# A change to a kernel

A Trainium2 kernel in raw Bass. Each change is traced through the code before it is run; then its result is given, and at the end why.

## The inputs

The reference program's inputs, by name, type and shape:

~~~text
x: float32 [6250, 256]
src: int32 [100000]
dst: int32 [100000]
edge_weight: float32 [100000]
L0_gnn_W: float32 [256, 256]
L0_gnn_b: float32 [256]
L0_mix_Wq: float32 [256, 256]
L0_mix_Wkv: float32 [512, 256]
L0_mix_Wproj: float32 [256, 256]
L0_mix_bproj: float32 [256]
L0_ffn_Wg: float32 [8, 256]
L0_ffn_bg: float32 [8]
L0_ffn_W1: float32 [8, 1024, 256]
L0_ffn_b1: float32 [8, 1024]
L0_ffn_W2: float32 [8, 256, 1024]
L0_ffn_b2: float32 [8, 256]
~~~

## The kernel

This version passes the check below. Parts that the changes do not touch are left out, as marked.

~~~python
import numpy as np
import concourse.bass as bass
from concourse import mybir
from contextlib import ExitStack
F32, F16, I32, U32, U16 = (mybir.dt.float32, mybir.dt.float16, mybir.dt.int32, mybir.dt.uint32, mybir.dt.uint16)
ALU = mybir.AluOpType
ACT = mybir.ActivationFunctionType
AX = mybir.AxisListType
P = 128
N, D = 6250, 256
NT = -(-N // P)
TAIL = N - (NT - 1) * P
NP = NT * P
E = 100000
EF = E // P
EC = EF + 1
ER = E - EF * P
ETM = (E + NT * (P - 1)) // P
UG, HG, QG = 12, 6, 4
ET = -(-ETM // (2 * UG)) * 2 * UG
W = 3
US = 17
assert EC % (2 * US) == 0
NE, H, TOP = 8, 1024, 2
MT = (TOP * N + NE * (P - 1)) // P
HB = H // P
DH = D // P
# ... lines 28 to 30 left out
MISC = 3924
CH = DH * NE * H // 1024
class Arena:
    def __init__(self, t, cols):
        self.t, self.at, self.cols = t, 0, cols
    def take(self, n, dt=F32):
        words = n if dt in (F32, I32, U32) else -(-n // 2)
        words += words % 2
        a = self.t[:, self.at:self.at + words]
        self.at += words
        assert self.at <= self.cols, (self.at, self.cols)
        return (a if dt == F32 else a.bitcast(dt))[:, 0:n]
class Core:
    pass
def matrix(a, n, m):
    return a.rearrange("p (n m) -> p n m", n=n, m=m)
# ... lines 47 to 50 left out
        self.before = self.n + self.k
# ... lines 52 to 55 left out
    def add(self, ins):
        self.k += 1
        ins.then_inc(self.sem, 1)
    def sync(self):
        self.e.wait_ge(self.sem, self.n + self.k)
    def link(self, ins):
        self.add(ins)
        self.sync()
def build(nc, A, out, stage=9):
    ctx = ExitStack()
    with ctx:
        c = Core()
        c.sem = lambda name: ctx.enter_context(nc.semaphore(name))
        sb = lambda name, n, dt=F32: ctx.enter_context(nc.sbuf_tensor(name, [P, n], dt))
        c.acc = sb("acc", NT * D)
        c.big = sb("big", 4 * 8192)
        c.rec = sb("rec", ET * W, I32)
        c.pos = sb("pos", ET, I32)
        c.misc = sb("misc", MISC)
        k = Arena(sb("consts", 424), 424)
        c.ident = k.take(P)
        c.ident16 = k.take(P, F16)
        c.before = k.take(P, F16)
        c.column = k.take(P)
        c.idx = [k.take(UG, I32) for _ in range(2)]
        c.spare = k.take(8)
        c.valid = k.take(1)
        c.scale = k.take(2)
        c.descale = k.take(2)
        ps = ctx.enter_context(nc.psum_tensor("ps", [P, 8 * 512], F32))
        c.bank = [ps[:, 512 * i:512 * i + 512] for i in range(8)]
        c.wide = [ps[:, 1024 * i:1024 * i + 1024] for i in range(4)]
        wide16 = c.big[:, :].bitcast(F16)
        c.w1 = [wide16[:, part * 16384:(part + 1) * 16384] for part in range(2)]
        c.w2 = wide16[:, 32768:65536]
        c.w2_parts = c.w2.rearrange("p (n a d) -> p n a d", a=2, d=D)
        c.acc3 = matrix(c.acc[:, :], NT, D)
        dram = lambda name, shape, dt=F32: nc.dram_tensor(name, shape, dt).ap()
        c.rec_d = dram("rec_d", (P * ET, W), I32)
# ... lines 95 to 101 stand in the diff
        if stage >= 3:
            graph(nc, c)
        if stage >= 4:
            route(nc, c, A)
            experts(nc, c, A)
            combine(nc, c, A, out)
        else:
            dump(nc, c, out, stage)
def dump(nc, c, out, stage):
    s = c.sem("dump")
    with nc.Block() as block:
        @block.sync
        def _(e):
            if stage == 1:
                e.dma_start(out[0:512, :].rearrange("(p a) d -> p (a d)", p=P)[:, 0:782], c.pos[:, 0:782].bitcast(F32)).then_inc(s, 16)
                e.wait_ge(s, 16)
            else:
                e.dma_start(out[0:(NT - 1) * P, :].rearrange("(t p) d -> p t d", p=P), c.acc3[:, 0:NT - 1, :]).then_inc(s, 16)
                e.wait_ge(s, 16)
                e.dma_start(out[(NT - 1) * P:N, :], c.acc3[0:TAIL, NT - 1, :]).then_inc(s, 16)
                e.wait_ge(s, 32)
def rank(nc, c, A):
    big, acc = Arena(c.big, 32768), Arena(c.acc, NT * D)
# ... lines 125 to 131 left out
    ones, upto, base = (acc.take(EC) for _ in range(3))
# ... lines 133 to 135 left out
    number = big.take(64)
# ... lines 137 to 145 left out
    s_load, s_out = (c.sem("rank_" + n) for n in ("load", "out"))
    s_preset, s_blank, s_k, s_hot, s_cnt, s_til, s_sta, s_end, s_row, s_base, s_pre, s_pos, s_rec, s_c, s_g, s_blkrow = (
        c.sem("rank_" + n) for n in ("preset", "blank", "consts", "hot", "counts", "tiles", "starts",
# ... lines 149 to 151 left out
    one = lambda a: a.rearrange("p (a t) -> p a t", a=1)
# ... lines 153 to 164 left out
    with nc.Block() as block:
        @block.sync
        def _(e):
            for t, a in inputs:
                e.dma_start(t[:, 0:EF], a[0:EF * P].rearrange("(p t) -> p t", p=P)).then_inc(s_load, 16)
            e.wait_ge(s_preset, 3)
            for t, a in inputs:
                e.dma_start(t[0:ER, EF:EC], a[EF * P:E].rearrange("(p t) -> p t", t=1)).then_inc(s_load, 16)
            e.wait_ge(s_blank, 2)
            e.dma_start(c.rec_d.rearrange("(p t) w -> p (t w)", p=P), blanks.rearrange("p t w -> p (t w)")).then_inc(s_out, 16)
            e.wait_ge(s_blkrow, 1)
            e.dma_start(c.blk_d, blk_row[0:1, :]).then_inc(s_out, 16)
            e.wait_ge(s_out, 32)
        @block.gpsimd
        def _(e):
            g = Chain(e, s_g)
            iota = lambda t, n: g.add(e.iota(t, pattern=[[1, n]], base=0, channel_multiplier=0,
                                             allow_small_or_imprecise_dtypes=True))
            select = lambda t, op, base, pattern, by: e.affine_select(
                out=t, in_=t, compare_op=op, fill=0.0, base=base, pattern=pattern, channel_multiplier=by).then_inc(s_k, 1)
# ... lines 185 to 202 left out
        def _(e):
            v = Chain(e, s_c)
            e.memset(src[:, EF:EC], NP + P).then_inc(s_preset, 1)
# ... lines 206 to 213 left out
            e.tensor_copy(c.ident16, c.ident).then_inc(s_k, 1)
            e.tensor_copy(c.before, before_f).then_inc(s_k, 1)
            e.tensor_scalar(pick256, pick1, 256.0, None, ALU.mult).then_inc(s_k, 1)
# ... lines 217 to 219 left out
            with e.Fori(0, NT // 7) as i:
                for u in range(7):
                    b = i * 7 + u
                    e.tensor_scalar(onehot[:, bass.ds(b, 1), :], one(blk16), number[:, bass.ds(b, 1)], None,
                                    ALU.is_equal).then_inc(s_hot, 1)
# ... lines 225 to 244 left out
            e.tensor_scalar(blk_row[0:1, :], row[0:1, 0:ET], float(D), None, ALU.mult).then_inc(s_blkrow, 1)
# ... lines 246 to 253 left out
        def _(e):
# ... lines 255 to 273 left out
            places(e, 0, 0, False)
            places(e, 1, 1, False)
            with e.Fori(1, (NT - 1) // 2) as i:
                for u in range(2):
                    places(e, i * 2 + u, u, True)
            places(e, NT - 1, 0, True)
class Step:
    def __init__(self, j, u, more=True):
        self.j, self.u, self.more, self.i = j, u, more, j * 2 + u
        self.zero = isinstance(j, int) and j == u == 0
        self.fresh = isinstance(j, int) and j == 0
# ... lines 285 to 290 stand in the diff
    assert steps % 2
    body(Step(0, 0))
    body(Step(0, 1))
    with e.Fori(1, steps // 2) as j:
        if chain:
            chain.enter(j - 1, 2 * per)
        for u in range(2):
            body(Step(j, u))
    if chain:
        chain.leave(steps // 2 - 1)
    body(Step(steps // 2, 0, False))
def carry(e, g, spare):
    g.sync()
    g.add(e.tensor_tensor(spare[:, 4:6], spare[:, 0:2], spare[:, 2:4], ALU.add))
def stats(e, v, c, st, mean, var, s_var):
# ... lines 306 to 317 left out
    e.scalar_tensor_tensor(out=var, in0=st[:, :, 0], scalar=1.0 / D, in1=var, op0=ALU.mult, op1=ALU.add).then_inc(s_var, 1)
def mix(nc, c, A):
    big, misc = Arena(c.big, 32768), Arena(c.misc, MISC)
# ... lines 321 to 328 left out
    xT = [matrix(big.take(D), DH, P) for _ in range(2)]
    low, ex = big.take(2 * D), big.take(2 * D)
# ... lines 331 to 335 left out
    bias, ones, zeros = big.take(D), big.take(P), big.take(D + 4)
    valid = c.valid
    most = big.take(6)
    most2, clamp, s_f, both = (big.take(4) for _ in range(4))
# ... lines 340 to 343 left out
    big.at = 24576
    raw = big.take(8192)
    to = [misc.take(US, I32) for _ in range(2)]
    what = [misc.take(US * W, I32) for _ in range(2)]
    spare = c.spare
    part = [misc.take(1024) for _ in range(2)]
    S = lambda name: c.sem("mix_" + name)
    s_x, s_x0, s_w, s_raw, s_red, s_v, s_g, s_std = map(S, (
        "x", "x0", "weights", "raw", "reduced", "vector", "gpsimd", "std"))
    s_sc = [S("scatter0"), S("scatter1")]
    s_xn, s_tr, s_xt, s_qk, s_vz, s_low, s_ex, s_kf, s_vo, s_zo, s_ctx = map(S, (
# ... lines 355 to 373 left out
    def norm(e, s):
        if not s.fresh:
            e.wait_ge(s_tr, s.i - 1)
        e.tensor_scalar(xn[s.u], c.acc3[:, bass.ds(s.i, 1), :], mean[:, bass.ds(s.i, 1)], rstd[:, bass.ds(s.i, 1)],
                        ALU.subtract, ALU.mult).then_inc(s_xn, 1)
    def features(e, s):
# ... lines 380 to 382 left out
        e.tensor_scalar(low, qk_ps[s.u], 0.0, None, ALU.min).then_inc(s_low, 1)
# ... lines 384 to 388 left out
        e.scalar_tensor_tensor(out=qT[:, :, bass.ds(s.i * P, P)], in0=matrix(qk_ps[s.u][:, 0:D], DH, P), scalar=0.0,
                               in1=matrix(ex[:, 0:D], DH, P), op0=ALU.max, op1=ALU.add).then_inc(s_kf, 1)
# ... lines 391 to 394 left out
    def xt_copy(e, s):
# ... lines 396 to 398 left out
        e.copy(xT[s.u], matrix(tr_ps[s.u][:, 0:D], DH, P)).then_inc(s_xt, 1)
    def copies(e, s):
        if s.more:
            xt_copy(e, s.next())
        e.wait_ge(s_low, s.i + 1)
        if not s.zero:
            e.wait_ge(s_kf, s.i)
        e.activation(ex, low, ACT.Exp).then_inc(s_ex, 1)
# ... lines 407 to 412 left out
        e.copy(vo[s.u][:, :, 0:P], matrix(vz_ps[s.u][:, 0:D], DH, P)).then_inc(s_vo, 1)
        if not s.fresh:
            e.wait_ge(s_zs[s.u], 16 * s.j)
        e.copy(zo[s.u], vz_ps[s.u][:, D:2 * D]).then_inc(s_zo, 1)
    def turn(e, s):
        e.wait_ge(s_xn, s.i + 1)
        if not s.fresh:
            e.wait_ge(s_xt, s.i - 1)
# ... lines 421 to 423 left out
    def project(e, s):
        if s.more:
            turn(e, s.next())
        e.wait_ge(s_xt, s.i + 1)
# ... lines 428 to 464 left out
    with nc.Block() as block:
        @block.sync
        def _(e):
# ... lines 468 to 482 left out
            def store(s):
                e.wait_ge(s_zo, s.i + 1)
                e.dma_start(c.z_d[bass.ds(s.i * P, P), :], zo[s.u]).then_inc(s_zs[s.u], 16)
# ... lines 486 to 489 left out
            for layer, name in enumerate(("w1T", "w2T")):
                def load(k, u):
                    e.dma_start(part[u], flat[name][:, bass.ds(k * 1024, 1024)]).then_inc(s_part[u], 16)
# ... lines 493 to 502 left out
        def _(e):
# ... lines 504 to 507 left out
            e.affine_select(out=valid, in_=valid, compare_op=ALU.is_gt, fill=0.0, base=TAIL,
                            pattern=[[0, 1]], channel_multiplier=-1).then_inc(s_k, 1)
            rec = matrix(c.rec[:, 0:EC * W], EC, W)
            def scatter(j, first, tail=False):
                for u in range(2):
                    if not first:
                        e.wait_ge(s_sc[u], 16 * US * j)
                    at = (j * 2 + u) * US
                    g.add(e.tensor_copy(to[u], c.pos[:, bass.ds(at, US)]))
                    g.add(e.tensor_copy(matrix(what[u], US, W), rec[:, bass.ds(at, US), :]))
                    carry(e, g, spare)
                    for n in range(US):
                        k = ER if tail and u == 1 and n == US - 1 else P
                        e.indirect_dma_start(out=c.rec_d, out_offset=bass.IndirectOffsetOnAxis(ap=to[u][0:k, n:n + 1], axis=0),
                                             in_=what[u][0:k, n * W:n * W + W], in_offset=None).then_inc(s_sc[u], 16)
# ... lines 523 to 532 left out
        def _(e):
# ... lines 534 to 583 left out
            e.tensor_scalar(both[0:2, 2:4], c.ident[0:2, 0:2], s_f[0:2, 1:2], None, ALU.mult).then_inc(s_mr, 1)
# ... lines 585 to 590 left out
            def low_part(layer, j, u):
                k = j * 2 + u
                e.wait_ge(s_hi, CH * layer + k + 1)
                e.scalar_tensor_tensor(out=pieces(layer, 1, k), in0=shaped(layer, part[u]), scalar=c.scale[:, layer:layer + 1],
                                       in1=pieces(layer, 0, k), op0=ALU.mult, op1=ALU.subtract).then_inc(s_lo, 1)
# ... lines 596 to 600 left out
        def _(e):
            e.wait_ge(s_var, 1)
            e.activation(std, var, ACT.Sqrt).then_inc(s_std, 1)
            xt_copy(e, Step(0, 0))
            e.wait_ge(s_k, 1)
            e.wait_ge(s_ones, 4)
            paired(e, NT, lambda s: copies(e, s))
            e.wait_ge(s_scale, 1)
            for layer in range(2):
                with e.Fori(0, CH // 2) as j:
                    for u in range(2):
                        k = j * 2 + u
                        e.wait_ge(s_part[u], 16 * (CH // 2 * layer + j + 1))
                        e.activation(pieces(layer, 0, k), shaped(layer, part[u]), ACT.Copy,
                                     scale=c.scale[:, layer:layer + 1]).then_inc(s_hi, 1)
        @block.tensor
        def _(e):
            e.wait_ge(s_w, 16 * 7)
            e.wait_ge(s_ones, 4)
            e.matmul(ctx_ps, zeros[:, 0:P], matrix(zeros[:, 0:DH * (P + 1)], DH, P + 1), start=True, stop=False)
            turn(e, Step(0, 0))
            paired(e, NT, lambda s: project(e, s))
            context_sum(e, Step(NT // 2, 0))
            e.matmul(ctx_ps, zeros[:, 0:P], matrix(zeros[:, 0:DH * (P + 1)], DH, P + 1), start=False, stop=True).then_inc(s_ctx, 1)
            e.wait_ge(s_bd, 1)
            e.wait_ge(s_zo, NT)
            attend(e, Step(0, 0))
            paired(e, NT, lambda s: out_proj(e, s))
            e.wait_ge(s_bmax, 1)
            e.transpose(c.bank[7][0:2, 0:P], most2, c.ident).then_inc(s_mt, 1)
            e.wait_ge(s_mr, 1)
            e.matmul(c.bank[7][:, 256:260], ones[0:2, :], both[0:2, :], start=True, stop=True).then_inc(s_mb, 1)
def graph(nc, c):
    misc = Arena(c.misc, MISC)
    rows = [misc.take(D) for _ in range(UG)]
# ... lines 636 to 639 left out
    S = lambda name: c.sem("graph_" + name)
    s_rec, s_near, s_idx, s_blk, s_g = map(S, ("rec", "near", "idx", "blk", "gpsimd"))
    s_row, s_mm, s_add = ([S(f"{name}{k}") for k in range(UG)] for name in ("row", "mm", "add"))
    s_hot = S("hot")
    idx, spare = c.idx, c.spare
    with nc.Block() as block:
        @block.sync
        def _(e):
            e.dma_start(c.rec[:, :], c.rec_d.rearrange("(p t) w -> p (t w)", p=P)).then_inc(s_rec, 16)
            e.dma_start(c.pos[0:1, :], c.blk_d).then_inc(s_blk, 16)
        def fetch(e, q, u):
            part = slice(u * UG, (u + 1) * UG) if isinstance(q, int) else bass.ds(q * UG, UG)
            e.copy(idx[u], rec[:, part, 0]).then_inc(s_idx, 1)
            e.copy(near[u], rec_f[:, part, 1:3]).then_inc(s_near, 1)
        @block.scalar
        def _(e):
            e.wait_ge(s_rec, 16)
            fetch(e, 0, 0)
            fetch(e, 1, 1)
            with e.Fori(1, turns // 2) as j:
                for u in range(2):
                    q = j * 2 + u
                    e.wait_ge(s_mm[UG - 1], q - 1)
                    fetch(e, q, u)
        def gather(e, g, q, u):
            for k in range(UG):
                if k % QG == 0:
                    if k == 0:
                        e.wait_ge(s_idx, q + 1)
                    if not (isinstance(q, int) and q == 0):
                        e.wait_ge(s_mm[k + QG - 1], q)
                    carry(e, g, spare)
                e.indirect_dma_start(out=rows[k], out_offset=None, in_=c.z_d,
                                     in_offset=bass.IndirectOffsetOnAxis(ap=idx[u][:, k:k + 1], axis=0)).then_inc(s_row[k], 16)
        @block.gpsimd
        def _(e):
            g = Chain(e, s_g)
            gather(e, g, 0, 0)
            gather(e, g, 1, 1)
            with e.Fori(1, turns // 2) as j:
                g.enter(j - 1, 2 * UG // QG)
                for u in range(2):
                    gather(e, g, j * 2 + u, u)
            g.leave(turns // 2 - 1)
        def one_hot(e, u, k):
            e.tensor_scalar(hot[k % HG], c.column, near[u][:, k, 0:1], near[u][:, k, 1:2],
                            ALU.is_equal, ALU.mult).then_inc(s_hot, 1)
        @block.vector
        def _(e):
# ... lines 689 to 692 left out
            def turn(q, u, more=True):
                _, starts = nc.values_load_multi_w_load_instructions(
                    c.pos[0:1, bass.ds(q * UG, UG)], engines=[mybir.EngineType.DVE], min_val=0, max_val=(NT - 1) * D)
                for k in range(UG):
# ... lines 697 to 709 left out
                    e.tensor_tensor(rows_of, rows_of, c.bank[k % HG][:, 0:D], ALU.add).then_inc(s_add[k], 1)
# ... lines 711 to 718 left out
        def _(e):
            with e.Fori(0, turns) as q:
                for k in range(UG):
                    e.wait_ge(s_hot, q * UG + k + 1)
                    e.wait_ge(s_row[k], 16 * (q + 1))
                    e.matmul(c.bank[k % HG][:, 0:D], hot[k % HG], rows[k], start=True, stop=True).then_inc(s_mm[k], 1)
def route(nc, c, A):
    misc, more, pos = Arena(c.misc, MISC), Arena(c.rec, ET * W), Arena(c.pos, ET)
    more.t = c.rec[:, :].bitcast(F32)
    pos.t = c.pos[:, :].bitcast(F32)
    c.prob = [pos.take(NT) for _ in range(TOP)]
# ... lines 730 to 735 stand in the diff
    scores = matrix(more.take(NT * NE), NT, NE)
    shared = more.at
    wg = matrix(more.take(DH * NE), DH, NE)
    bg, ones = more.take(NE), more.take(P)
    xn = [misc.take(D) for _ in range(2)]
    xT = [matrix(misc.take(D), DH, P) for _ in range(2)]
    tok = [misc.take(2 * D, F16) for _ in range(2)]
    S = lambda name: c.sem("route_" + name)
    s_w, s_v, s_var, s_std, s_ones, s_xn, s_tr, s_xt, s_gate, s_hi, s_lo = map(S, (
        "weights", "vector", "var", "std", "ones", "xn", "tr", "xt", "gate", "hi", "lo"))
    s_score = S("score")
    s_st = [S("store0"), S("store1")]
    def score(e, s):
        e.wait_ge(s_gate, s.i + 1)
        e.copy(scores[:, bass.ds(s.i, 1), :], g_ps[s.u][:, 0:NE].rearrange("p (a t) -> p a t", a=1)).then_inc(s_score, 1)
    tr_ps, g_ps = [c.bank[4], c.bank[5]], [c.bank[0], c.bank[1]]
    def norm(e, s):
# ... lines 753 to 755 left out
        e.tensor_scalar(xn[s.u], c.acc3[:, bass.ds(s.i, 1), :], mean[:, bass.ds(s.i, 1)], rstd[:, bass.ds(s.i, 1)],
                        ALU.subtract, ALU.mult).then_inc(s_xn, 1)
    def turn(e, s):
        e.wait_ge(s_xn, s.i + 1)
        if not s.fresh:
            e.wait_ge(s_xt, s.i - 1)
# ... lines 762 to 764 left out
    def gate(e, s):
        if s.more:
            turn(e, s.next())
        e.wait_ge(s_xt, s.i + 1)
# ... lines 769 to 773 left out
    with nc.Block() as block:
        @block.sync
        def _(e):
            e.dma_start(wg, A["gate_wT"]).then_inc(s_w, 16)
            e.dma_start(bg[0:1, :], A["gate_b"]).then_inc(s_w, 16)
            def store(s):
                e.wait_ge(s_lo, s.i + 1)
                e.dma_start(c.tok_d[bass.ds(s.i * P, P), :], tok[s.u]).then_inc(s_st[s.u], 16)
            paired(e, NT, store)
            e.wait_ge(s_st[0], 16 * (NT // 2 + 1))
            e.wait_ge(s_st[1], 16 * (NT // 2))
        @block.vector
        def _(e):
            v = Chain(e, s_v)
            e.memset(ones, 1.0).then_inc(s_ones, 1)
            stats(e, v, c, st, mean, var, s_var)
            e.wait_ge(s_std, 1)
            v.link(e.reciprocal(rstd, std))
            norm(e, Step(0, 0))
            def split(s):
                if s.more:
                    norm(e, s.next())
                e.wait_ge(s_hi, s.i + 1)
                e.tensor_tensor(tok[s.u][:, D:2 * D], xn[s.u], tok[s.u][:, 0:D], ALU.subtract).then_inc(s_lo, 1)
            paired(e, NT, split)
        @block.scalar
        def _(e):
            e.wait_ge(s_var, 1)
            e.activation(std, var, ACT.Sqrt).then_inc(s_std, 1)
            def copies(s):
                e.wait_ge(s_tr, s.i + 1)
                if not s.fresh:
                    e.wait_ge(s_gate, s.i - 1)
                e.copy(xT[s.u], matrix(tr_ps[s.u][:, 0:D], DH, P)).then_inc(s_xt, 1)
                if not s.fresh:
                    e.wait_ge(s_st[s.u], 16 * s.j)
                e.copy(tok[s.u][:, 0:D], xn[s.u]).then_inc(s_hi, 1)
                if not s.zero:
                    score(e, s.prev())
            paired(e, NT, copies)
            score(e, Step(NT // 2, 0))
        @block.tensor
        def _(e):
            e.wait_ge(s_w, 32)
            e.wait_ge(s_ones, 1)
            turn(e, Step(0, 0))
            paired(e, NT, lambda s: gate(e, s))
    misc.at = 0
    more.at = shared
    share = c.share
# ... lines 824 to 826 left out
    slots, after = matrix(misc.take(NE * NT), NE, NT), matrix(misc.take(NE * NT), NE, NT)
# ... lines 828 to 830 left out
    last_e, past, tiles, ends, shift = (misc.take(NE) for _ in range(5))
# ... lines 832 to 843 left out
    with nc.Block() as block:
        @block.vector
        def _(e):
# ... lines 847 to 893 left out
            v.link(e.memset(c.experts, 0))
            v.add(e.tensor_copy(c.experts[:, 1:, 0], order[:, 1:MT - 1:2]))
            v.add(e.tensor_copy(c.experts[:, :, 1], order[:, 0:MT:2]))
            v.add(e.tensor_copy(c.experts[:, 0:MT // 2, 2], order[:, 1:MT:2]))
        @block.scalar
        def _(e):
            e.wait_ge(s_gap, 1)
            e.activation(ex, gap, ACT.Exp).then_inc(s_ex, 1)
        @block.tensor
        def _(e):
            e.wait_ge(s_mask, 1)
# ... lines 905 to 912 stand in the diff
    hot_tile = [matrix(misc.take(7 * MT), 7, MT) for _ in range(2)]
    who = c.bank[2][:, 0:MT]
    s_n, s_c3, s_rows = map(S, ("number", "chain3", "rows"))
    s_used = [S("used0"), S("used1")]
# ... lines 917 to 929 stand in the diff
                v.link(e.tensor_copy(flat(tile_f[k]), part))
            def hots(g, first=False):
                some = lambda a: a[:, bass.ds(g, 1), :].rearrange("p a (t b) -> p (a t) b", b=1)
                for k in range(TOP):
                    if not first:
                        e.wait_ge(s_used[k], g)
                    v.add(e.tensor_tensor(hot_row[k], c.column.rearrange("p (a t) -> p a t", a=1).to_broadcast([P, 7, P]),
# ... lines 937 to 943 stand in the diff
                hots(g)
# ... lines 945 to 951 stand in the diff
                for k in range(TOP):
                    e.wait_ge(s_rows, g * TOP + k + 1)
                    for n in range(7):
                        l = e.matmul(who, hot_row[k][:, n, :], hot_tile[k][:, n, :], start=start and k == n == 0,
                                     stop=stop and k == TOP - 1 and n == 6)
                    l.then_inc(s_used[k], 1)
            sums(0, start=True)
            with e.Fori(1, NT // 7 - 1) as g:
                sums(g)
            sums(NT // 7 - 1, stop=True)
def experts(nc, c, A):
    misc, more = Arena(c.misc, MISC), Arena(c.rec, ET * W)
    more.t = c.rec[:, :].bitcast(F32)
    xs = [misc.take(2 * D, F16) for _ in range(2)]
    xT = [matrix(misc.take(2 * D, F16), 2 * DH, P) for _ in range(2)]
    y, y2 = ([misc.take(D) for _ in range(2)] for _ in range(2))
    bias = misc.take(H, F16)
    select = misc.take(NE * P, F16)
    more.at = NT * NE
    at_high = more.at
    high, low = ([matrix(more.take(H, F16), HB, P) for _ in range(2)] for _ in range(2))
    bias_f = more.t[:, at_high:at_high + H]
    S = lambda name: c.sem("experts_" + name)
    s_y2 = S("y2")
# ... lines 976 to 988 stand in the diff
            e.wait_ge(s_xt, s.i - 1)
# ... lines 990 to 1021 stand in the diff
            if not s.fresh and n == 0:
                e.wait_ge(s_out, s.i - 1)
            part = slice(n * half, (n + 1) * half)
            e.activation(high[s.u][:, part, :], h_ps[s.u][:, part, :], ACT.Relu).then_inc(s_high, 1)
    def result(e, s):
        e.wait_ge(s_out, s.i + 1)
        if not s.fresh:
            e.wait_ge(s_ys[s.u], 16 * s.j)
        e.activation(y2[s.u], y_ps[s.u][:, D:2 * D], ACT.Copy, scale=c.descale[:, 1:2]).then_inc(s_y2, 1)
    def total(e, s):
        e.wait_ge(s_y2, s.i + 1)
        e.scalar_tensor_tensor(out=y[s.u], in0=y_ps[s.u][:, 0:D], scalar=c.descale[:, 1:2], in1=y2[s.u],
                               op0=ALU.mult, op1=ALU.add).then_inc(s_y, 1)
    with nc.Block() as block:
        @block.sync
        def _(e):
# ... lines 1038 to 1049 stand in the diff
            e.wait_ge(s_sel, 1)
            for n, base in enumerate((0, -32)):
                e.affine_select(out=matrix(select, NE, P), in_=matrix(select, NE, P), compare_op=ALU.not_equal, fill=1.0,
                                base=base, pattern=[[-1, NE], [0, P]], channel_multiplier=1).then_inc(s_sel, 1)
                e.wait_ge(s_sel, n + 2)
            g = Chain(e, s_g)
# ... lines 1056 to 1066 stand in the diff
            e.wait_ge(s_b0, 2)
            e.activation(bias[0:NE, :], bias_f[0:NE, :], ACT.Copy, scale=c.scale[0:NE, 0:1]).then_inc(s_bh, 1)
            e.activation(bias[32:32 + NE, :], bias_f[32:32 + NE, :], ACT.Copy, scale=c.scale[32:32 + NE, 0:1]).then_inc(s_bh, 1)
            def step(s):
                e.wait_ge(s_tr, s.i + 1)
                if not s.fresh:
                    e.wait_ge(s_h, 2 * s.i - 2)
                e.copy(xT[s.u], tr_ps[s.u]).then_inc(s_xt, 1)
                if not s.zero:
                    relu(e, s.prev())
                    if not s.first2:
                        result(e, s.prev().prev())
# ... lines 1079 to 1083 left out
        def _(e):
            e.memset(bias_f, 0.0).then_inc(s_b0, 1)
            e.memset(bias, 0.0).then_inc(s_b0, 1)
            e.wait_ge(s_bh, 2)
            e.scalar_tensor_tensor(out=bias[32:32 + NE, :], in0=bias_f[32:32 + NE, :], scalar=c.scale[32:32 + NE, 0:1],
                                   in1=bias[32:32 + NE, :], op0=ALU.mult, op1=ALU.subtract).then_inc(s_bias, 1)
            def rest(s):
                for n in range(2):
                    e.wait_ge(s_high, 2 * s.i + 1 + n)
                    if not s.fresh and n == 0:
                        e.wait_ge(s_out, s.i - 1)
                    part = slice(n * half, (n + 1) * half)
                    e.scalar_tensor_tensor(out=low[s.u][:, part, :], in0=h_ps[s.u][:, part, :], scalar=0.0,
                                           in1=high[s.u][:, part, :], op0=ALU.max, op1=ALU.subtract).then_inc(s_low, 1)
# ... lines 1098 to 1100 left out
            total(e, Step(MT // 2 - 1, 1))
            total(e, Step(MT // 2, 0))
        @block.tensor
        def _(e):
            e.wait_ge(s_bias, 1)
            e.wait_ge(s_sel, 3)
            turn(e, Step(0, 0))
            known = {}
            def step(s):
                if s.u == 0:
                    _, x = nc.values_load_multi_w_load_instructions(
                        c.experts[0:1, bass.ds(s.j, 1), 0:3], engines=[mybir.EngineType.PE], min_val=0, max_val=NE - 1)
# ... lines 1113 to 1201 stand in the diff
    import numpy as _np
    import concourse.bacc as _bacc
    from concourse import mybir as _mybir
    from concourse.bass_utils import run_bass_kernel_spmd as _run
    a = {k.replace("L0_", ""): _np.asarray(v) for k, v in inputs.items()}
    rows = lambda w: w.reshape(DH, P, -1).transpose(1, 0, 2)
    lay = {"x": a["x"], "src": a["src"], "dst": a["dst"], "edge_weight": a["edge_weight"],
           "gnn_wT": rows(a["gnn_W"].T), "gnn_b": a["gnn_b"].reshape(1, D),
           "q_wT": rows(a["mix_Wq"].T), "kv_wT": rows(a["mix_Wkv"].T),
           "proj_wT": rows(a["mix_Wproj"].T), "proj_b": a["mix_bproj"].reshape(1, D),
           "gate_wT": rows(a["ffn_Wg"].T), "gate_b": a["ffn_bg"].reshape(1, NE),
           "w1T": a["ffn_W1"].transpose(2, 0, 1).reshape(DH, P, NE * H).transpose(1, 0, 2),
# ... lines 1214 to 1226 left out
~~~

## The check

Each version is built for the chip and then run in the instruction-level simulator with its race detector on. The run must end, and the outputs must be finite and agree with the reference within bounds. A version can fail by a data race, a semaphore race, a deadlock, NaN or inf, wrong values, a read of memory that it has not written, or a refusal by the build. The simulator fills memory that was never written with NaN and refuses most reads of bytes that still belong to an earlier tile.

## Change 1, to the kernel above

~~~diff
--- before.py
+++ after.py
@@ -95,7 +95,7 @@
         c.blk_d = dram("blk_d", (1, ET), I32)
         c.z_d = dram("z_d", (NP, D))
         c.tok_d = dram("tok_d", (NP, 2 * D), F16)
-        c.y_d = dram("y_d", (MT * P, D))
+        c.y_d = dram("y_d", (TOP * NP + MT * P, D))
         rank(nc, c, A)
         if stage >= 2:
             mix(nc, c, A)
@@ -285,6 +285,8 @@
         self.first2 = self.fresh
     def next(self):
         return Step(self.j + self.u, 1 - self.u)
+    def later(self, n):
+        return Step(self.j + n // 2, self.u)
     def prev(self):
         return Step(self.j - 1 + self.u, 1 - self.u)
 def paired(e, steps, body, chain=None, per=0):
@@ -730,6 +732,7 @@
     c.slot = [pos.take(NT, I32) for _ in range(TOP)]
     c.experts = matrix(pos.take((MT + 1) * 2, I32), (MT + 1) // 2, 4)
     c.token = pos.take(MT, I32)
+    c.dest = pos.take(MT, I32)
     c.share = matrix(more.take(NT * NE), NT, NE)
     st = matrix(more.take(NT * 6), NT, 6)
     mean, var, std, rstd = (more.take(NT) for _ in range(4))
@@ -905,8 +908,10 @@
             e.wait_ge(s_c, 1)
             e.matmul(flat(above), c.before, flat(mask16), start=True, stop=True)
             e.matmul(flat(sums), ones16, flat(mask16), start=True, stop=True).then_inc(s_cnt, 1)
-    misc.at = 0
-    number = misc.take(NT)
+    misc.at, more.at = 0, shared
+    number = [misc.take(NT) for _ in range(TOP)]
+    nowhere = more.take(MT)
+    empty, row_of = more.take(MT), more.take(MT)
     row_f, tile_f = ([matrix(misc.take(NT), NT // 7, 7) for _ in range(TOP)] for _ in range(2))
     part = misc.take(NT, I32)
     hot_row = [matrix(misc.take(7 * P), 7, P) for _ in range(2)]
@@ -917,13 +922,17 @@
     with nc.Block() as block:
         @block.gpsimd
         def _(e):
-            e.iota(number, pattern=[[P, NT]], base=0, channel_multiplier=1, allow_small_or_imprecise_dtypes=True).then_inc(s_n, 1)
+            for k in range(TOP):
+                e.iota(number[k], pattern=[[TOP * P, NT]], base=k + 1, channel_multiplier=TOP,
+                       allow_small_or_imprecise_dtypes=True).then_inc(s_n, 1)
+            e.iota(nowhere, pattern=[[P, MT]], base=TOP * NP, channel_multiplier=1,
+                   allow_small_or_imprecise_dtypes=True).then_inc(s_n, 1)
         @block.vector
         def _(e):
             v = Chain(e, s_c3)
-            e.wait_ge(s_n, 1)
-            v.link(e.tensor_tensor(number[:, NT - 1:NT], number[:, NT - 1:NT], c.valid, ALU.mult))
+            e.wait_ge(s_n, TOP + 1)
             for k in range(TOP):
+                v.add(e.tensor_tensor(number[k][:, NT - 1:NT], number[k][:, NT - 1:NT], c.valid, ALU.mult))
                 v.link(e.tensor_scalar(part, c.slot[k], P - 1, None, ALU.bitwise_and))
                 v.link(e.tensor_copy(flat(row_f[k]), part))
                 v.link(e.tensor_scalar(part, c.slot[k], 7, None, ALU.logical_shift_right))
@@ -937,7 +946,7 @@
                                           some(row_f[k]).to_broadcast([P, 7, P]), ALU.is_equal))
                     v.link(e.tensor_tensor(hot_tile[k], c.column[:, 0:MT].rearrange("p (a t) -> p a t", a=1).to_broadcast([P, 7, MT]),
                                            some(tile_f[k]).to_broadcast([P, 7, MT]), ALU.is_equal))
-                    e.tensor_tensor(hot_tile[k], hot_tile[k], some(matrix(number, NT // 7, 7)).to_broadcast([P, 7, MT]), ALU.mult).then_inc(s_rows, 1)
+                    e.tensor_tensor(hot_tile[k], hot_tile[k], some(matrix(number[k], NT // 7, 7)).to_broadcast([P, 7, MT]), ALU.mult).then_inc(s_rows, 1)
             hots(0, True)
             with e.Fori(1, NT // 7) as g:
                 v.enter(g - 1, 2 * TOP)
@@ -945,7 +954,14 @@
             v.leave(NT // 7 - 1)
             for k in range(TOP):
                 e.wait_ge(s_used[k], NT // 7)
-            e.tensor_copy(c.token, who)
+            v.add(e.tensor_scalar(empty, who, 0.0, None, ALU.is_equal))
+            v.sync()
+            v.add(e.tensor_tensor(nowhere, empty, nowhere, ALU.mult))
+            v.link(e.scalar_tensor_tensor(out=row_of, in0=who, scalar=-1.0, in1=empty, op0=ALU.add, op1=ALU.add))
+            v.link(e.tensor_copy(c.dest, row_of))
+            v.add(e.tensor_scalar(c.token, c.dest, TOP // 2, None, ALU.logical_shift_right))
+            v.link(e.tensor_tensor(row_of, row_of, nowhere, ALU.add))
+            v.link(e.tensor_copy(c.dest, row_of))
         @block.tensor
         def _(e):
             def sums(g, start=False, stop=False):
@@ -976,13 +992,15 @@
     s_b, s_b0, s_bh, s_bias, s_sel, s_tr, s_xt, s_h, s_high, s_low, s_y, s_out = map(S, (
         "b1", "b1_0", "b1_high", "bias", "select", "tr", "xt", "h", "high", "low", "y", "out"))
     s_g = S("gpsimd")
-    at = [misc.take(1, I32) for _ in range(2)]
+    at, to = ([misc.take(1, I32) for _ in range(2)] for _ in range(2))
+    AHEAD = 4
     s_xs, s_ys = [S("xs0"), S("xs1")], [S("ystore0"), S("ystore1")]
     tr_ps = [matrix(c.bank[u][:, 0:D].bitcast(F16), 2 * DH, P) for u in range(2)]
     h_ps = [matrix(c.wide[1 + u], HB, P) for u in range(2)]
     y_ps = [c.bank[6], c.bank[7]]
     half = HB // 2
     w1h, w1l = c.w1
+    BEHIND = ((), (), (0,), (1,), (2,), (3, 4), (5,), (6, 7))
     def turn(e, s):
         e.wait_ge(s_xs[s.u], 16 * (s.j + 1))
         if not s.fresh:
@@ -990,32 +1008,33 @@
         for n in range(2 * DH):
             l = e.transpose(tr_ps[s.u][:, n, :], xs[s.u][:, n * P:n * P + P], c.ident16)
         l.then_inc(s_tr, 1)
-    def first(e, s, x):
-        e.wait_ge(s_xt, s.i + 1)
-        for m in range(HB):
-            if not s.fresh and m % half == 0:
-                e.wait_ge(s_low, 2 * s.i - 3 + m // half)
-            o = h_ps[s.u][:, m, :]
-            e.matmul(o, bias[:, m * P:m * P + P], select[:, bass.ds(x * P, P)], start=True, stop=False)
-            for h in range(DH):
-                at = bass.ds(x * H + (h * NE * H + m * P), P)
-                e.matmul(o, w1h[:, at], xT[s.u][:, h, :], start=False, stop=False)
-                e.matmul(o, w1h[:, at], xT[s.u][:, DH + h, :], start=False, stop=False)
-                l = e.matmul(o, w1l[:, at], xT[s.u][:, h, :], start=False, stop=h == DH - 1)
-            if m % half == half - 1:
-                l.then_inc(s_h, 1)
-    def second(e, s, x):
-        e.wait_ge(s_low, 2 * s.i + 2)
-        if not s.fresh:
+    def first(e, s, x, m):
+        if m == 0:
+            e.wait_ge(s_xt, s.i + 1)
+        if not s.fresh and m % half == 0:
+            e.wait_ge(s_low, 2 * s.i - 3 + m // half)
+        o = h_ps[s.u][:, m, :]
+        e.matmul(o, bias[:, m * P:m * P + P], select[:, bass.ds(x * P, P)], start=True, stop=False)
+        for h in range(DH):
+            at = bass.ds(x * H + (h * NE * H + m * P), P)
+            e.matmul(o, w1h[:, at], xT[s.u][:, h, :], start=False, stop=False)
+            e.matmul(o, w1h[:, at], xT[s.u][:, DH + h, :], start=False, stop=False)
+            l = e.matmul(o, w1l[:, at], xT[s.u][:, h, :], start=False, stop=h == DH - 1)
+        if m % half == half - 1:
+            l.then_inc(s_h, 1)
+    def second(e, s, x, m):
+        if m % half == 0:
+            e.wait_ge(s_low, 2 * s.i + 1 + m // half)
+        if m == 0 and not s.fresh:
             e.wait_ge(s_y, s.i - 1)
-        for m in range(HB):
-            at = x * (2 * D) + m * NE * 2 * D
-            if m == HB - 1:
-                e.matmul(y_ps[s.u][:, 0:D], low[s.u][:, m, :], c.w2[:, bass.ds(at, D)], start=False, stop=False)
-            l = e.matmul(y_ps[s.u], high[s.u][:, m, :], c.w2[:, bass.ds(at, 2 * D)], start=m == 0, stop=m == HB - 1)
-            if m < HB - 1:
-                e.matmul(y_ps[s.u][:, 0:D], low[s.u][:, m, :], c.w2[:, bass.ds(at, D)], start=False, stop=False)
-        l.then_inc(s_out, 1)
+        at = x * (2 * D) + m * NE * 2 * D
+        if m == HB - 1:
+            e.matmul(y_ps[s.u][:, 0:D], low[s.u][:, m, :], c.w2[:, bass.ds(at, D)], start=False, stop=False)
+        l = e.matmul(y_ps[s.u], high[s.u][:, m, :], c.w2[:, bass.ds(at, 2 * D)], start=m == 0, stop=m == HB - 1)
+        if m < HB - 1:
+            e.matmul(y_ps[s.u][:, 0:D], low[s.u][:, m, :], c.w2[:, bass.ds(at, D)], start=False, stop=False)
+        else:
+            l.then_inc(s_out, 1)
     def relu(e, s):
         for n in range(2):
             e.wait_ge(s_h, 2 * s.i + 1 + n)
@@ -1038,12 +1057,6 @@
             e.wait_ge(s_b0, 1)
             e.dma_start(bias_f[0:NE, :], A["b1"]).then_inc(s_b, 16)
             e.dma_start(bias_f[32:32 + NE, :], A["b1"]).then_inc(s_b, 16)
-            def store(s):
-                e.wait_ge(s_y, s.i + 1)
-                e.dma_start(c.y_d[bass.ds(s.i * P, P), :], y[s.u]).then_inc(s_ys[s.u], 16)
-            paired(e, MT, store)
-            e.wait_ge(s_ys[0], 16 * (MT // 2 + 1))
-            e.wait_ge(s_ys[1], 16 * (MT // 2))
         @block.gpsimd
         def _(e):
             e.memset(select, 0.0).then_inc(s_sel, 1)
@@ -1056,11 +1069,29 @@
             def gather(s):
                 if not s.fresh:
                     e.wait_ge(s_tr, s.i - 1)
-                g.add(e.tensor_copy(at[s.u], c.token[:, bass.ds(s.i, 1)]))
+                column = bass.ds(s.i, 1) if not isinstance(s.i, int) else slice(s.i, s.i + 1)
+                g.add(e.tensor_copy(at[s.u], c.token[:, column]))
                 carry(e, g, c.spare)
                 e.indirect_dma_start(out=xs[s.u], out_offset=None, in_=c.tok_d,
                                      in_offset=bass.IndirectOffsetOnAxis(ap=at[s.u][:, 0:1], axis=0)).then_inc(s_xs[s.u], 16)
-            paired(e, MT, gather, g, 2)
+            def scatter(s):
+                e.wait_ge(s_y, s.i + 1)
+                if not s.fresh:
+                    e.wait_ge(s_ys[s.u], 16 * s.j)
+                g.add(e.tensor_copy(to[s.u], c.dest[:, bass.ds(s.i, 1)]))
+                carry(e, g, c.spare)
+                e.indirect_dma_start(out=c.y_d, out_offset=bass.IndirectOffsetOnAxis(ap=to[s.u][:, 0:1], axis=0),
+                                     in_=y[s.u], in_offset=None).then_inc(s_ys[s.u], 16)
+            def both(s):
+                scatter(s)
+                gather(s.later(AHEAD))
+            for i in range(AHEAD):
+                gather(Step(i // 2, i % 2))
+            paired(e, MT - AHEAD, both, g, 4)
+            for i in range(MT - AHEAD, MT):
+                scatter(Step(i // 2, i % 2))
+            e.wait_ge(s_ys[0], 16 * (MT // 2 + 1))
+            e.wait_ge(s_ys[1], 16 * (MT // 2))
         @block.scalar
         def _(e):
             e.wait_ge(s_b, 32)
@@ -1113,89 +1144,111 @@
                     known[-1], known[0], known[1] = x
                 if s.more:
                     turn(e, s.next())
-                first(e, s, known[s.u])
-                if not s.zero:
-                    second(e, s.prev(), known[s.u - 1])
+                for m in range(HB):
+                    first(e, s, known[s.u], m)
+                    if not s.zero:
+                        for n in BEHIND[m]:
+                            second(e, s.prev(), known[s.u - 1], n)
             paired(e, MT, step)
-            second(e, Step(MT // 2, 0), known[0])
+            for m in range(HB):
+                second(e, Step(MT // 2, 0), known[0], m)
 def combine(nc, c, A, out):
-    misc = Arena(c.misc, MISC)
-    ys = [[misc.take(D) for _ in range(TOP)] for _ in range(2)]
-    o, first = ([misc.take(D) for _ in range(2)] for _ in range(2))
-    at = [misc.take(TOP, I32) for _ in range(2)]
-    b2 = misc.take(D)
-    cb = [misc.take(NE) for _ in range(2)]
+    G = 7
+    steps = NT // G
+    big, misc = Arena(c.big, 4 * 8192), Arena(c.misc, MISC)
+    ys = [big.take(G * TOP * D).rearrange("p (t k d) -> p t k d", t=G, k=TOP) for _ in range(2)]
+    b2 = matrix(big.take(G * D), G, D)
+    cb = [misc.take(G * NE) for _ in range(2)]
     cbT = [misc.take(P) for _ in range(2)]
+    rows, pairs = G * NE, -(-G // 2)
     S = lambda name: c.sem("combine_" + name)
-    s_b2, s_cb, s_ct, s_cbT, s_b = map(S, ("b2", "cb", "ct", "cbT", "b"))
-    ct_ps, b_ps = [c.bank[2], c.bank[3]], [c.bank[6], c.bank[7]]
-    s_g, s_v, s_o = map(S, ("gpsimd", "vector", "o"))
-    s_y, s_st = [S("y0"), S("y1")], [S("store0"), S("store1")]
-    one = lambda a: a.rearrange("p (a d) -> p a d", a=1)
+    s_b2, s_z, s_cb, s_ct, s_cbT, s_b, s_v, s_read, s_o, s_st = map(S, (
+        "b2", "zero", "cb", "ct", "cbT", "b", "vector", "read", "o", "store"))
+    s_y = [S("y0"), S("y1")]
+    b_ps = [matrix(c.bank[m], 2, D) for m in range(pairs)]
+    ct_ps = [c.bank[pairs], c.bank[pairs + 1]]
+    tiles = lambda s, n, k: bass.ds(s.i * G + n, k)
     with nc.Block() as block:
-        @block.gpsimd
-        def _(e):
-            g = Chain(e, s_g)
-            def gather(s):
+        @block.sync
+        def _(e):
+            def load(s):
                 if not s.fresh:
                     e.wait_ge(s_o, s.i - 1)
-                for k in range(TOP):
-                    g.add(e.tensor_copy(at[s.u][:, k:k + 1], c.slot[k][:, bass.ds(s.i, 1)]))
-                carry(e, g, c.spare)
-                for k in range(TOP):
-                    e.indirect_dma_start(out=ys[s.u][k], out_offset=None, in_=c.y_d,
-                                         in_offset=bass.IndirectOffsetOnAxis(ap=at[s.u][:, k:k + 1], axis=0)).then_inc(s_y[s.u], 16)
-            paired(e, NT, gather, g, 3)
-        @block.vector
-        def _(e):
-            v = Chain(e, s_v)
-            def add(s):
-                e.wait_ge(s_b, s.i + 1)
-                v.link(e.tensor_tensor(one(first[s.u]), one(b_ps[s.u][:, 0:D]), c.acc3[:, bass.ds(s.i, 1), :], ALU.add))
-                e.wait_ge(s_y[s.u], 16 * TOP * (s.j + 1))
-                v.link(e.scalar_tensor_tensor(out=first[s.u], in0=ys[s.u][0], scalar=c.prob[0][:, bass.ds(s.i, 1)],
-                                              in1=first[s.u], op0=ALU.mult, op1=ALU.add))
-                if not s.fresh:
-                    e.wait_ge(s_st[s.u], 16 * s.j)
-                e.scalar_tensor_tensor(out=o[s.u], in0=ys[s.u][1], scalar=c.prob[1][:, bass.ds(s.i, 1)],
-                                       in1=first[s.u], op0=ALU.mult, op1=ALU.add).then_inc(s_o, 1)
-            paired(e, NT, add, v, 2)
+                full = G if s.more else G - 1
+                for n, size, to in ((s.i * G * P, full * P, ys[s.u][:, 0:full]), (N - TAIL, TAIL, ys[s.u][0:TAIL, G - 1:G])):
+                    if size:
+                        e.dma_start(to.rearrange("p t k d -> p t (k d)"),
+                                    c.y_d[bass.ds(TOP * n, TOP * size), :].rearrange(
+                                        "(t p k) d -> p t (k d)", p=min(P, size), k=TOP)).then_inc(s_y[s.u], 16)
+                    if s.more:
+                        break
+            paired(e, steps, load)
         @block.scalar
         def _(e):
-            def copies(s):
+            def shares(s):
                 if not s.fresh:
                     e.wait_ge(s_ct, s.i - 1)
-                e.copy(cb[s.u].rearrange("p (a n) -> p a n", a=1), c.share[:, bass.ds(s.i, 1), :]).then_inc(s_cb, 1)
+                e.copy(matrix(cb[s.u], G, NE), c.share[:, tiles(s, 0, G), :]).then_inc(s_cb, 1)
                 if not s.fresh:
-                    e.wait_ge(s_b, s.i - 1)
+                    e.wait_ge(s_b, pairs * (s.i - 1))
                 e.wait_ge(s_ct, s.i + 1)
-                e.copy(cbT[s.u][0:NE, :], ct_ps[s.u][0:NE, 0:P]).then_inc(s_cbT, 1)
-            paired(e, NT, copies)
+                e.copy(cbT[s.u][0:rows, :], ct_ps[s.u][0:rows, 0:P]).then_inc(s_cbT, 1)
+            e.wait_ge(s_z, 1)
+            for t in range(G):
+                e.dma_start(b2[t * NE:t * NE + NE, t, :], A["b2"]).then_inc(s_b2, 16)
+            paired(e, steps, shares)
+            e.wait_ge(s_o, steps)
+            e.dma_start(out[N - TAIL - (G - 1) * P:N - TAIL, :].rearrange("(t p) d -> p t d", p=P),
+                        c.acc3[:, NT - G:NT - 1, :]).then_inc(s_st, 16)
+            e.dma_start(out[N - TAIL:N, :], c.acc3[0:TAIL, NT - 1, :]).then_inc(s_st, 16)
+            e.wait_ge(s_st, 16 * (steps + 1))
+        @block.gpsimd
+        def _(e):
+            with e.Fori(0, steps - 1) as i:
+                e.wait_ge(s_o, i + 1)
+                e.dma_start(out[bass.ds(i * (G * P), G * P), :].rearrange("(t p) d -> p t d", p=P),
+                            c.acc3[:, bass.ds(i * G, G), :]).then_inc(s_st, 16)
+        @block.vector
+        def _(e):
+            v = Chain(e, s_v)
+            e.memset(b2, 0.0).then_inc(s_z, 1)
+            def add(s):
+                for m in range(pairs):
+                    e.wait_ge(s_b, pairs * s.i + m + 1)
+                    k = min(2, G - 2 * m)
+                    a = c.acc3[:, tiles(s, 2 * m, k), :]
+                    l = e.tensor_tensor(a, b_ps[m][:, 0:k, :], a, ALU.add).then_inc(s_read, 1)
+                e.wait_ge(s_read, pairs * s.i + pairs)
+                e.wait_ge(s_y[s.u], 16 * (s.j + (1 if s.more else 2)))
+                for k in range(TOP):
+                    for n in range(G):
+                        t = tiles(s, n, 1)
+                        a = c.acc3[:, t, :]
+                        l = e.scalar_tensor_tensor(out=a, in0=ys[s.u][:, n:n + 1, k, :], scalar=c.prob[k][:, t], in1=a,
+                                                   op0=ALU.mult, op1=ALU.add)
+                        if k < TOP - 1:
+                            v.add(l)
+                        elif n == G - 1:
+                            l.then_inc(s_o, 1)
+                    if k < TOP - 1:
+                        v.sync()
+            paired(e, steps, add, v, G)
         @block.tensor
         def _(e):
-            e.wait_ge(s_b2, 16)
+            e.wait_ge(s_b2, 16 * G)
             def bias(s):
                 e.wait_ge(s_cb, s.i + 1)
                 if not s.fresh:
                     e.wait_ge(s_cbT, s.i - 1)
-                e.transpose(ct_ps[s.u][0:NE, 0:P], cb[s.u], c.ident).then_inc(s_ct, 1)
+                e.transpose(ct_ps[s.u][0:rows, 0:P], cb[s.u], c.ident).then_inc(s_ct, 1)
                 e.wait_ge(s_cbT, s.i + 1)
-                if not s.fresh:
-                    e.wait_ge(s_o, s.i - 1)
-                e.matmul(b_ps[s.u][:, 0:D], cbT[s.u][0:NE, :], b2[0:NE, :], start=True, stop=True).then_inc(s_b, 1)
-            paired(e, NT, bias)
-        @block.sync
-        def _(e):
-            e.dma_start(b2[0:NE, :], A["b2"]).then_inc(s_b2, 16)
-            def store(s):
-                e.wait_ge(s_o, s.i + 1)
-                if s.more:
-                    e.dma_start(out[bass.ds(s.i * P, P), :], o[s.u]).then_inc(s_st[s.u], 16)
-                else:
-                    e.dma_start(out[N - TAIL:N, :], o[s.u][0:TAIL, :]).then_inc(s_st[s.u], 16)
-            paired(e, NT, store)
-            e.wait_ge(s_st[0], 16 * (NT // 2 + 1))
-            e.wait_ge(s_st[1], 16 * (NT // 2))
+                for n in range(G):
+                    if n % 2 == 0 and not s.zero:
+                        e.wait_ge(s_read, pairs * (s.i - 1) + n // 2 + 1)
+                    l = e.matmul(b_ps[n // 2][:, n % 2, :], cbT[s.u][0:rows, :], b2[0:rows, n, :], start=True, stop=True)
+                    if n % 2 or n == G - 1:
+                        l.then_inc(s_b, 1)
+            paired(e, steps, bias)
 _INS = ["x", "src", "dst", "edge_weight", "gnn_wT", "gnn_b", "q_wT", "kv_wT", "proj_wT", "proj_b",
         "gate_wT", "gate_b", "w1T", "b1", "w2T", "b2"]
 def kernel(**inputs):
~~~

### Trace

1. Diff by hunk.
- `y_d` grows to `TOP*NP+MT*P` rows. `Step.later` is added. `c.dest` is taken from pos.
- Route, third part: `number` becomes a pair, and `nowhere`, `empty`, `row_of` go in `more` at `shared`. `s_n` gets three increments. The tail derives `c.dest` and `c.token` from `who` (bank 2).
- Experts: new `to`, `AHEAD`, `BEHIND`. `first`/`second` take one `m`. The sync stores leave, and gpsimd scatters by `c.dest` and gathers four ahead.
- Combine is rewritten: groups of 7 tiles, linear loads, in-place sums in `acc3`, banks 0-3 for bias, banks 4-5 for transposes, and semaphores `s_z`, `s_read`, `s_st`.

2. Constants: NT=49, TAIL=106, NP=6272, MT=105, ET=840. `y_d` has 12544+13440=25984 rows. Pos holds 100+100+212+106+106=624 of 840 words. Third-part misc: 100+200+50+1792+1472=3614 of 3924. From the printed takes, `shared` is 392+294+200+392=1278, and three takes of 106 end at 1596 of 2520. Experts misc is 3072+8. Combine's big part is 7168+1792 of 32768. All fit.

3. Do the row numbers come out right? `number[k]` is 256t+2p+k+1, so 2·token+k+1. Pads in tile 48 are zeroed by `c.valid`. A used slot gives `who-1+0` = 2·token+k; an empty one gives 0-1+1=0. The shift by `TOP//2`=1 gives the token, or 0. `nowhere` for empty slots is 12544+128i+p, at most 25983, inside the tensor. Used rows are distinct and so are the spare rows, so no destination repeats. Values stay below 2^24.

4. Is that vector chain ordered? The `number` multiply is an `add`, and the following `link` waits for it. `empty` is synced before its two readers. `c.dest` is linked before the shift reads it, and the next `link` also covers the shift before `c.dest` is rewritten. `row_of` is rewritten only after the first copy has been linked. `s_n` reaches 3 = `TOP + 1`. `hots` still makes 4 chained adds per trip, as `v.enter(g - 1, 2 * TOP)` wants. Only `who` is in PSUM in each instruction.

5. Gather buffers with four ahead: there are still two `xs`. Gathers 0 and 1 do not wait. Gather 2 is Step(1,0), waits `s_tr>=1`; gather 3 waits 2; gather 4, `Step(2,0)`, waits 3. `turn(i-2)` itself waited for `s_xs`, so `xs[u]` and `at[u]` are free and each `s_xs` has one DMA in flight. `paired` with 101 steps: bodies 0, 1, j=1..49 (i=2..99, gathers to 103), then i=100 and gather 104. Scatters 101..104 follow. Each `both` makes 4 adds, matching per=4; the 8 prologue adds enter `before = n + k`.

6. Can gpsimd block PE by waiting in `scatter(0)` before gather 4? `s_y>=1` needs `total(0)`. The two final totals are 103 and 104, so totals lag by two; lines 1098-1100 are left out. Taking the later place, after `rest(2)`: it needs `relu(2)` in scalar step 3, hence turn(3) and first(2), both in PE step 2, which needs gathers up to 3 only. Gather 4 is first wanted by turn(4) in PE step 3. Generally scatter(i) needs PE step i+2, while turn(i+4) is in step i+3. No cycle.

7. Is `y[u]` safe against the scatter? `result` waits `s_ys[s.u] >= 16*s.j`, and `total` waits for `s_y2` after that. At i=2 the wait is 16, scatter 0 finished. `to[u]` is guarded by the same count in `scatter`. Final waits: 53 even scatters =848, 52 odd =832; both match. The Trainium skill's DMA page says only the full 16 means landed, and each count here is full with one DMA in flight.

8. PE interleave. In step i, `BEHIND` runs second(i-1) pieces 0..7 in order. `second` m=0 waits `s_low>=2i+1`, m=4 waits `2i+2`: halves 0-3 and 4-7 of `low`, and `high` precedes `low`. For second(0) in PE step 1, rest(0) needs relu(0) in scalar step 1, needing turn(1) and first(0), both earlier. For second(2) in PE step 3, `s_y>=1` needs PE work no later than first(2), issued in step 2. `y_ps` is bank 6/7 and `h_ps` banks 2-5, so the open `y` group is untouched by starts in `first`. The increment remains on the last m=7 matmul.

9. Combine loads. Step i reads rows 1792i, 1792 of them, as (t p k): token order matches `acc3`. The last: 6 tiles from token 5376, then 106 tokens from 6144. The final row is 12499, and every row below 12500 was scattered. `s_y[0]` gets 3+2 DMAs =80, and the wait is 16·(3+2)=80; `s_y[1]` peaks at 48. Reloading `ys[u]` waits `s_o>=i-1`. At the last step, partitions 106-127 of slot 6 hold step 4's data: written, finite, never stored.

10. Bias path. `b2` is zeroed, `s_z`, then seven 8-row DMAs on the diagonal, 112 counts. `cb` has 56 columns, so the transpose fills 56 partitions and 7 matmuls use K=56. Four `s_b` per step: `cbT[u]` reuse at i=2 waits 4, correct. Does PE overwrite a bank being read? For i=1, n=0 waits `s_read>=1`, n=6 waits 4; vector reads bank m only after its `s_b`. Two starts in one bank only clear bits, per the Trainium skill's PSUM page; nothing accumulates later, so data stay.

11. Vector sums. Four `s_read` per step, waited before the k=0 pass; 7 adds then `v.sync()` before k=1, per=G. Only the last k=1 op increments `s_o`. Do the six before it count as complete? The skill's TensorE page calls ACT/DVE strict FIFO, and its VectorE page has the next op start only after the pipe drains, so the last completion follows theirs. The sums of the next group touch other tiles.

12. Stores. gpsimd sends groups 0..5 after `s_o>=i+1`; scalar sends tiles 42-47 and the 106-row tail after `s_o>=7`. Total 6+2 DMAs =128 = 16·8, the only wait on `s_st`. The removed store waits guarded `o`, which no longer exists. Scalar finishes all shares before waiting `s_o`, so no cycle.

13. Weighing: no fault is reached. The riskiest access is the gpsimd scatter of `y` placed before the next gather; the two-step lag of `total` and `AHEAD = 4` close it, with `16 * s.j` closing reuse. Second is `s_o` on only the last of seven updates. The remaining risk lies in left-out lines and builder limits. The forecast is a pass.

Verdict before the run: it passes the check (chance of passing: 85 in 100).

### Result

The version failed with a semaphore race.

~~~text
SemaphoreRace: Activation (I-6765) increments semaphore 253:combine_store from 96 to 112 and is not ordered after Pool (I-7338)'s wait for it >= 96, which can be met by Pool (I-6792) (incremented it to 16), Pool (I-6792) (incremented it to 32), Pool (I-6792) (incremented it to 48), Pool (I-6792) (incremented it to 64), Pool (I-6792) (incremented it to 80), Pool (I-6792) (incremented it to 96) and also by Pool (I-6792) (incremented it to 32), Pool (I-6792) (incremented it to 48), Pool (I-6792) (incremented it to 64), Pool (I-6792) (incremented it to 80), Pool (I-6792) (incremented it to 96) and this update: on hardware the wait may pass after either.
~~~

## Trying a fix

The message names two sources for `s_st` (`combine_store`). Pool's loop stores groups 0 to 5, one +16 each: 96. Activation adds +16 for each of its two tail stores, the update shown being 96 to 112. Pool's wait for 96 is no printed line; it is likely emitted by the builder for Pool's own six stores. Activation waits only for `s_o` to reach `steps`, which Vector raises, so five Pool stores and one tail store also make 96. The change's shared `s_st` set this off. A repair must leave only Pool's increments on `s_st`. Index 253 makes a new semaphore a risk. `s_b2` has only Activation DMAs, and TensorE's wait for 112 precedes the last `s_o`. No other printed DMA semaphore of the change mixes issuers.

~~~diff
--- before.py
+++ after.py
@@ -1200,7 +1200,7 @@
             e.wait_ge(s_o, steps)
             e.dma_start(out[N - TAIL - (G - 1) * P:N - TAIL, :].rearrange("(t p) d -> p t d", p=P),
-                        c.acc3[:, NT - G:NT - 1, :]).then_inc(s_st, 16)
-            e.dma_start(out[N - TAIL:N, :], c.acc3[0:TAIL, NT - 1, :]).then_inc(s_st, 16)
-            e.wait_ge(s_st, 16 * (steps + 1))
+                        c.acc3[:, NT - G:NT - 1, :]).then_inc(s_b2, 16)
+            e.dma_start(out[N - TAIL:N, :], c.acc3[0:TAIL, NT - 1, :]).then_inc(s_b2, 16)
+            e.wait_ge(s_b2, 16 * (G + 2))
         @block.gpsimd
         def _(e):
@@ -1209,4 +1209,5 @@
                 e.dma_start(out[bass.ds(i * (G * P), G * P), :].rearrange("(t p) d -> p t d", p=P),
                             c.acc3[:, bass.ds(i * G, G), :]).then_inc(s_st, 16)
+            e.wait_ge(s_st, 16 * (steps - 1))
         @block.vector
         def _(e):
~~~

`s_st` now ends at 96 with Pool as its only source, so a wait for 96 counts all six stores. `s_b2` goes from 112 to 144 only after the last `s_o`, which follows TensorE's wait through `s_b`; Activation's wait for 144 counts seven loads and two stores. Space and the number of semaphores stay unchanged. The remaining risk is a second fault hidden behind the first, such as `s_o` on only the last of seven updates. Chance of passing: 84 in 100.

The patched version passed the check.

The run confirms the split: `s_st` now counts only Pool's stores, and Activation's tail stores count on `s_b2`. That cures the shared count (not run on a chip). Activation no longer waits for all eight stores; Pool waits for its own six. That the builder emits Pool's wait for 96, and that a new semaphore at index 253 is a risk, stay guesses. The added Pool wait was not tested alone. No other printed place needs the mend.

## Why change 1 failed

The deciding rule is about a wait for at least a count: an increment that it did not count, and that could meet the wait in place of a counted one, is safe only when ordered after the wait, or after the increments that the wait counted. The two tail stores were ordered after neither. Before the change, `store` ran on sync alone, with one semaphore for each buffer and sync's own final waits.

On a chip, the DMA page says stores sharing a semaphore let a partial wait pass early, so Pool could go on before its sixth store lands. Activation still waits for 128, every increment, and no printed line reads `out` after Pool's wait. What follows that wait is not printed, so harm is unclear (not run).

The trace in hindsight. Step 12 went wrong. It counted "6+2 DMAs =128 = 16·8, the only wait on `s_st`" and checked only that the total matched. The message shows another wait on it, Pool's for 96, which stands in no printed line. The step never asked whether one engine's own partial total could be met with the other's increments. The `then_inc(s_st, 16)` sites under `@block.gpsimd` and `@block.scalar` showed the sharing. Step 13's "no fault is reached" carried the error on.

No run refuted the conclusion of step 11, but its reason claimed too much. It let the last update's `l.then_inc(s_o, 1)` stand for the six before it because the queue is FIFO and the pipe drains. The VectorE page says that drain is a start-to-start gap and not a data-visibility fence. The patched version keeps those lines and the simulator accepted them, which settles nothing about the chip. The 80 and 48 on `s_y` in step 9 and the 624 words of pos in step 2 recount correctly.

To carry over. When a change splits stores over two issuing engines, list for each DMA semaphore every engine that increments it, and test whether any wait, printed or not, can be met with an increment that is ordered neither after that wait nor after the increments it counts; a correct grand total on a final wait does not answer that.
